# A change to a kernel

A Trainium2 kernel in raw Bass. Each change is traced through the code before it is run; then its result is given, and at the end why.

## The reference

~~~python
import numpy as np
import jax
import jax.numpy as jnp
def _softmax(x, axis=-1):
    return jax.nn.softmax(x, axis=axis)
def _gelu(x):
    return jax.nn.gelu(x, approximate=True)
def _silu(x):
    return jax.nn.silu(x)
def _sigmoid(x):
    return jax.nn.sigmoid(x)
def _layernorm(x, axis=-1, eps=1e-5):
    m = jnp.mean(x, axis=axis, keepdims=True)
    v = jnp.var(x, axis=axis, keepdims=True)
    return (x - m) / jnp.sqrt(v + eps)
def _scatter_add(tgt, idx, src, axis=0):
    return tgt.at[idx].add(src)
def _segment_sum(src, seg, n):
    return jax.ops.segment_sum(src, seg, n)
kernel_name = 'mk_adj_resnorm_d2_adj_64_948a06'
def setup_inputs(seed: int = 0):
    np.random.seed(seed)
    _w = jnp.asarray
    def _rec_inputs():
        import jax
        import jax.numpy as jnp
        _gk = jax.random.key(seed)
        x = -0.006082 + 1.001 * jax.random.normal(jax.random.fold_in(_gk, 1), (128, 128, 64), jnp.float32)
        _w = (1.0 + jnp.arange(128, dtype=jnp.float32)) ** -0.5
        _w = _w / _w.mean()
        _pij = jnp.clip(0.0625 * _w[:, None] * _w[None, :], 0.0, 1.0)
        _a = jax.random.uniform(jax.random.fold_in(_gk, 2), (128, 128, 128)) < _pij
        _a = jnp.logical_or(_a, jnp.swapaxes(_a, -1, -2))
        _a = jnp.logical_or(_a, jnp.eye(128, dtype=bool))
        _af = _a.astype(jnp.float32)
        _af = _af * jax.random.uniform(jax.random.fold_in(_gk, 3), (128, 128, 128), jnp.float32, 0.05, 4.42607)
        adj = _af
        return x, adj
    x, adj = _rec_inputs()
    def _L0_gnn_setup():
        import jax, jax.numpy as jnp
        import numpy as np
        key = jax.random.key(seed)
        ks = jax.random.split(key, 6)
        B, N, F, H, O = (2, 512, 64, 192, 64)
        x = jax.random.normal(ks[0], (B, N, F), dtype=jnp.float32)
        adj = jax.random.normal(ks[1], (B, N, N), dtype=jnp.float32)
        W1 = jax.random.normal(ks[2], (2 * F, H), dtype=jnp.float32) * (1.0 / np.sqrt(2 * F))
        b1 = jax.random.normal(ks[3], (H,), dtype=jnp.float32) * 0.02
        W2 = jax.random.normal(ks[4], (H, O), dtype=jnp.float32) * (1.0 / np.sqrt(H))
        b2 = jax.random.normal(ks[5], (O,), dtype=jnp.float32) * 0.02
        return {'x': x, 'adj': adj, 'W1': W1, 'b1': b1, 'W2': W2, 'b2': b2}
    _L0_gnn_all = _L0_gnn_setup()
    _L0_gnn_in = {k: v for k, v in _L0_gnn_all.items() if k in ('W1', 'b1', 'W2', 'b2', )}
    del _L0_gnn_all
    def _L1_gnn_setup():
        import jax, jax.numpy as jnp
        import numpy as np
        B, N, H = (4, 4096, 64)
        key = jax.random.key(seed)
        ks = jax.random.split(key, 12)
        s = 1.0 / np.sqrt(H)
        h = jax.random.normal(ks[0], (B, N, H), dtype=jnp.float32)
        A = jax.random.uniform(ks[1], (B, N, N), dtype=jnp.float32)
        W1 = jax.random.normal(ks[2], (H, H), dtype=jnp.float32) * s
        b1 = jnp.zeros((H,), dtype=jnp.float32)
        W2 = jax.random.normal(ks[3], (H, H), dtype=jnp.float32) * s
        b2 = jnp.zeros((H,), dtype=jnp.float32)
        W_ih = jax.random.normal(ks[4], (3 * H, H), dtype=jnp.float32) * s
        b_ih = jnp.zeros((3 * H,), dtype=jnp.float32)
        W_hh = jax.random.normal(ks[5], (3 * H, H), dtype=jnp.float32) * s
        b_hh = jnp.zeros((3 * H,), dtype=jnp.float32)
        return {'h': h, 'A': A, 'W1': W1, 'b1': b1, 'W2': W2, 'b2': b2, 'W_ih': W_ih, 'b_ih': b_ih, 'W_hh': W_hh, 'b_hh': b_hh}
    _L1_gnn_all = _L1_gnn_setup()
    _L1_gnn_in = {k: v for k, v in _L1_gnn_all.items() if k in ('W1', 'b1', 'W2', 'b2', 'W_ih', 'b_ih', 'W_hh', 'b_hh', )}
    del _L1_gnn_all
    return {
        "x": x,
        "adj": adj,
        "L0_gnn_W1": _L0_gnn_in["W1"],
        "L0_gnn_b1": _L0_gnn_in["b1"],
        "L0_gnn_W2": _L0_gnn_in["W2"],
        "L0_gnn_b2": _L0_gnn_in["b2"],
        "L1_gnn_W1": _L1_gnn_in["W1"],
        "L1_gnn_b1": _L1_gnn_in["b1"],
        "L1_gnn_W2": _L1_gnn_in["W2"],
        "L1_gnn_b2": _L1_gnn_in["b2"],
        "L1_gnn_W_ih": _L1_gnn_in["W_ih"],
        "L1_gnn_b_ih": _L1_gnn_in["b_ih"],
        "L1_gnn_W_hh": _L1_gnn_in["W_hh"],
        "L1_gnn_b_hh": _L1_gnn_in["b_hh"],
    }
def reference(x, adj, L0_gnn_W1, L0_gnn_b1, L0_gnn_W2, L0_gnn_b2, L1_gnn_W1, L1_gnn_b1, L1_gnn_W2, L1_gnn_b2, L1_gnn_W_ih, L1_gnn_b_ih, L1_gnn_W_hh, L1_gnn_b_hh):
    import jax
    import jax.numpy as jnp
    def _L0_gnn_ref(x, adj, W1, b1, W2, b2):
        import jax, jax.numpy as jnp
        import numpy as np
        F = x.shape[-1]
        mask = (adj > 0.0).astype(x.dtype)
        W1a, W1b = (W1[:F], W1[F:])
        xj_proj = x @ W1a
        diff = x[:, :, None, :] - x[:, None, :, :]
        h = jax.nn.relu(xj_proj[:, :, None, :] + diff @ W1b + b1)
        hm = jnp.einsum('bjkh,bjk->bjh', h, mask)
        deg = jnp.sum(mask, axis=-1)
        return hm @ W2 + deg[..., None] * b2
    def _L1_gnn_ref(h, A, W1, b1, W2, b2, W_ih, b_ih, W_hh, b_hh):
        import jax, jax.numpy as jnp
        import numpy as np
        B, N, H = (4, 4096, 64)
        m = jax.nn.relu(jnp.einsum('bnh,hk->bnk', h, W1) + b1)
        m = jax.nn.relu(jnp.einsum('bnh,hk->bnk', m, W2) + b2)
        msg = jax.nn.relu(jnp.einsum('bij,bjh->bih', A, m))
        gi = jnp.einsum('bnh,gh->bng', msg, W_ih) + b_ih
        gh = jnp.einsum('bnh,gh->bng', h, W_hh) + b_hh
        i_r, i_z, i_n = jnp.split(gi, 3, axis=-1)
        h_r, h_z, h_n = jnp.split(gh, 3, axis=-1)
        r = jax.nn.sigmoid(i_r + h_r)
        z = jax.nn.sigmoid(i_z + h_z)
        n = jnp.tanh(i_n + r * h_n)
        return (1.0 - z) * n + z * h
    x = _layernorm(x + _L0_gnn_ref(x, adj, L0_gnn_W1, L0_gnn_b1, L0_gnn_W2, L0_gnn_b2), axis=-1)
    x = _layernorm(x + _L1_gnn_ref(x, adj, L1_gnn_W1, L1_gnn_b1, L1_gnn_W2, L1_gnn_b2, L1_gnn_W_ih, L1_gnn_b_ih, L1_gnn_W_hh, L1_gnn_b_hh), axis=-1)
    return x
_drawn_inputs = setup_inputs
def setup_inputs(seed=0):
    import zlib
    import numpy as np
    out = dict(_drawn_inputs(seed))
    spreads = {'L1_gnn_b1': (0.0, 0.1),
     'L1_gnn_b2': (0.0, 0.1),
     'L1_gnn_b_ih': (0.0, 0.8),
     'L1_gnn_b_hh': (0.0, 0.8)}
    factors = {'L0_gnn_b1': 3.024}
    for name, (base, spread) in spreads.items():
        noise = np.random.default_rng([zlib.crc32(name.encode()), seed]).standard_normal(out[name].shape)
        drawn = base * np.exp(spread * noise) if base else spread * noise
        out[name] = jnp.asarray(drawn.astype(out[name].dtype))
    for name, factor in factors.items():
        out[name] = (out[name] * factor).astype(out[name].dtype)
    return out
~~~

## The kernel

This version passes the check below. Parts that the changes do not touch are left out, as marked.

~~~python
from contextlib import ExitStack
import numpy as np
import concourse.bass as bass
from concourse import mybir
F32 = mybir.dt.float32
BF16 = mybir.dt.bfloat16
I32 = mybir.dt.int32
ALU = mybir.AluOpType
ACT = mybir.ActivationFunctionType
AX = mybir.AxisListType
NB = 128
N = 128
F = 64
H = 192
GB = 8
NG = NB // GB
PG = GB // 2
NP = NB // 2
# ... lines 19 to 23 left out
CI = 0
CTX = CI + 128
# ... lines 26 to 34 left out
NC = CC1 + 64
def constants():
    c = np.zeros((128, NC), np.float32)
    i = np.arange(128)
    c[:, CI:CI + 128] = np.eye(128)
# ... lines 40 to 52 left out
class Queues:
# ... lines 54 to 58 left out
    def put(self, engine, make, waits=(), done=None, n=1):
        token = None
        if done:
            if done not in self.sems:
                self.sems[done] = self.sem(done)
                self.value[done] = 0
            self.value[done] += n
            token = (done, self.value[done])
        self.lists[engine].append((make, [w for w in waits if w], done, n))
        return token
    def run(self, name, engine):
        seen = {}
        for make, waits, done, n in self.lists[name]:
            need = {}
            for s, v in waits:
# ... lines 74 to 78 left out
            last = make(engine)
            if done:
                last.then_inc(self.sems[done], n)
def build(nc, adj, adjt, xt, w1, w1bt, b1, w2, b2, w1g, b1g, w2g, b2g, wih, bih, whh, bhh, cst, out):
    ctx = ExitStack()
    with ctx:
        def sb(name, shape, dt=F32):
            return ctx.enter_context(nc.sbuf_tensor(name, shape, dt))
        q = Queues(lambda name: ctx.enter_context(nc.semaphore(name)))
        T = {}
        def put(*args, **kw):
            return q.put(*args, **kw)
        def tk(name, i):
            return T.get((name, i))
        cs = sb("cs", [128, NC])
# ... lines 94 to 99 left out
        on3 = sb("on3", [128, 128], BF16)
        wuv = sb("wuv", [128, 2 * H + F])
# ... lines 102 to 110 left out
        br = sb("br", [3, H + F], BF16)
# ... lines 112 to 120 left out
        AT = [sb(f"AT{i}", [128, GB, 128]) for i in range(3)]
        XT = [sb(f"XT{i}", [128, PG, 128]) for i in range(3)]
        M8 = sb("M8", [128, GB, 128], BF16)
        RK = sb("RK", [128, GB, 128], BF16)
        Q8 = [sb(f"Q8{i}", [128, GB, 128], BF16) for i in range(2)]
        CM = sb("CM", [128, GB, NTH])
        NV = sb("NV", [128, GB], BF16)
        N12 = [sb(f"N12{i}", [128, GB], BF16) for i in range(2)]
# ... lines 129 to 135 stand in the diff
        SS = sb("SS", [128, 2, 128], BF16)
        SE = sb("SE", [128, 2, 128], BF16)
        OV = sb("OV", [128, 2, 128], BF16)
        OVF = sb("OVF", [128, 2, 128])
        GS = sb("GS", [128, 512], BF16)
        OK = [sb(f"OK{i}", [128, C1, 512], BF16) for i in range(2)]
        OK0 = [sb(f"OKX{i}", [128, C0 - C1, 256], BF16) for i in range(2)]
        OT = [sb(f"OT{i}", [128, 2, 128]) for i in range(2)]
        UV = [sb(f"UV{i}", [128, 2, H]) for i in range(2)]
# ... lines 145 to 147 left out
        S = [sb(f"S{i}", [128, 2, H]) for i in range(2)]
        Z = sb("Z", [128, 2, H])
        MT = [sb(f"MT{i}", [128, 2, 128]) for i in range(3)]
        ST = sb("ST", [128, 512])
        XR = [sb(f"XR{i}", [128, GB, F]) for i in range(2)]
        X1 = sb("X1", [128, GB, F])
        SQ = sb("SQ", [128, GB, F])
        st = sb("st", [128, 4, GB])
        XG = sb("XG", [128, PG, 128])
        M1 = sb("M1", [128, PG, 128])
        M2 = sb("M2", [128, GB, F])
        MS = sb("MS", [128, PG, 128])
        GR = sb("GR", [128, 512])
        GZ = sb("GZ", [128, 512])
        GN = sb("GN", [128, 512])
        GT = sb("GT", [128, 512])
        fb = sb("fb", [128, 1], BF16)
        fi = sb("fi", [1, 1], I32)
# ... lines 166 to 183 stand in the diff
            t_ms = put("gpsimd", lambda e, t=t: e.memset(t, 0.0), (), "ms")
        t_ms = put("gpsimd", lambda e: e.memset(st[:, 3, :], -0.5), (), "ms")
        t_one = put("gpsimd", lambda e: e.memset(on3[:], 1.0), (), "ones")
        t_c = dma(cs[:], cst, "dc")
        for h in range(2):
            dma(wa[64 * h:64 * h + 64, :], w1[0:F, :], "dw")
            dma(wuv[64 * h:64 * h + 64, H + F:2 * H + F], w1[F:2 * F, :], "dw")
# ... lines 191 to 194 left out
        dma(b2r[:], b2.rearrange("(a n) -> a n", a=1).to_broadcast([3, F]), "dw")
        dma(bs[:, 0, 0:H], b1.rearrange("(a n) -> a n", a=1).to_broadcast([3, H]), "dw")
        t_w = dma(bs[:, 1, 0:F], b2g.rearrange("(a n) -> a n", a=1).to_broadcast([3, F]), "dw")
        def load(g):
            T["A8", g] = dma(A8[g % 2][:], adj[:, g * GB:(g + 1) * GB, :], f"dA{g % 2}", [tk("mask", g - 2)])
            T["XT", g] = dma(XT[g % 3][:], xt[:, g * PG:(g + 1) * PG, :], f"dY{g % 3}",
                             [tk("o0", PG * (g - 3) + PG - 1)])
            T["AT", g] = dma(AT[g % 3][:], adjt[:, g * GB:(g + 1) * GB, :], f"dT{g % 3}",
                             [tk("mt", PG * (g - 3) + PG - 1), tk("msg", g - 3)])
        load(0)
        for h in range(2):
            s = slice(64 * h, 64 * h + 64)
# ... lines 207 to 215 left out
        for d, s in ((idb[:], CI), (trx[:], CTX), (tri[:], CTI), (iot[:], CIO)):
            put("vector", lambda e, d=d, s=s: e.tensor_copy(d, cs[:, s:s + 128]), [t_c], "cb")
        put("vector", lambda e: e.tensor_copy(rst[:], cs[:, CRS:CRS + GB * 128]), [], "cb")
        put("vector", lambda e: e.tensor_copy(mlr[:], cs[0:2, CML:CML + 384]), [], "cb")
        put("vector", lambda e: e.tensor_copy(BDC[:, 0:64], cs[:, CC0:CC0 + 64]), [], "cb")
        t_cb = put("vector", lambda e: e.tensor_copy(BDC[:, 64:128], cs[:, CC1:CC1 + 64]), [], "cb")
        t_wu = put("vector", lambda e: e.tensor_tensor(wuv[:, 0:H], wa[:], wuv[:, H + F:2 * H + F], ALU.add), [t_w], "wu")
        t = put("vector", lambda e: e.tensor_reduce(wst[:, 0:2], w2r[:], AX.X, ALU.add), [t_w], "wc")
        t = put("vector", lambda e: e.scalar_tensor_tensor(
            w2c[:], wst[:, 0:2].unsqueeze(2).to_broadcast([128, 2, F]), -1.0 / F, w2r[:], ALU.mult, ALU.add), [t], "wc")
        t_w2 = t
        t = put("vector", lambda e: e.tensor_reduce(wst[0:3, 2:3], b2r[:], AX.X, ALU.add), [], "wc")
        t = put("vector", lambda e: e.scalar_tensor_tensor(
            bs[:, 0, H:H + F], wst[0:3, 2:3].to_broadcast([3, F]), -1.0 / F, b2r[:], ALU.mult, ALU.add), [t, t_ms], "wc")
        w = [t]
        for i in range(3):
            src = bs if i == 0 else be
            t = put("vector", lambda e, i=i, src=src: e.tensor_copy(bp[:, :, i, :], src[:]), w, "bp")
            if i < 2:
                t = put("vector", lambda e, i=i, src=src: e.tensor_tensor(be[:], src[:], bp[:, :, i, :], ALU.subtract),
                        [t], "bp")
            w = [t]
        for i in range(3):
            sel = cs[0:3, CSL + i:CSL + i + 1]
            if i == 0:
                t = put("vector", lambda e, i=i, sel=sel: e.tensor_scalar(be[:], bp[:, :, i, :], sel, None, ALU.mult),
                        [t_c] + w, "bp")
            else:
                t = put("vector", lambda e, i=i, sel=sel: e.scalar_tensor_tensor(
                    be[:], bp[:, :, i, :], sel, be[:], ALU.mult, ALU.add), [t], "bp")
        put("vector", lambda e: e.tensor_copy(br[:], be[:, 0, :]), [t], "bp")
# ... lines 247 to 253 stand in the diff
                e.matmul(PS[s, b, 0:F], wbt[:, 0, :], w2c[:, 0, :], start=True, stop=False)
                last = e.matmul(PS[s, b, 0:F], wbt[:, 1, :], w2c[:, 1, :], start=False, stop=True)
            return last
# ... lines 257 to 263 stand in the diff
                               [T["A8", g], tk("q8", g - 1)], "mask")
            yield
            T["rk", g] = put("vector", lambda e: e.tensor_tensor_scan(
                RK[:].rearrange("p b n -> p (b n)"), rst[:], M8[:].rearrange("p b n -> p (b n)"), 0.0, ALU.mult, ALU.add),
                [T["mask", g], t_cb, tk("nn", g - 1)], "rk")
            yield
            T["q8", g] = put("vector", lambda e: e.tensor_tensor(Q8[i][:], M8[:], RK[:], ALU.mult),
                             [T["rk", g], tk("gp", PG * (g - 2) + PG - 1)], "q8")
            a = put("vector", lambda e: e.tensor_tensor(
                CM[:], RK[:, :, 127:128].to_broadcast([128, GB, NTH]),
                cs[:, CTH:CTH + NTH].unsqueeze(1).to_broadcast([128, GB, NTH]), ALU.is_gt),
                [T["rk", g]], "cm")
            def red(e):
                with nc.allow_low_precision(reason="counts up to 15"):
                    return e.tensor_reduce(NV[:], CM[:], AX.X, ALU.add)
            a = put("vector", red, [a, tk("off", g - 1)], "nv")
# ... lines 280 to 286 stand in the diff
            T["off", g] = put("tensor", off, [a] + w, "off")
            s = slice(g * GB, (g + 1) * GB)
            t = put("vector", lambda e: e.scalar_tensor_tensor(
                NN[:, s], NV[:], -float(C1), RK[:, :, 127], ALU.mult, ALU.add), [], "nn")
# ... lines 291 to 309 stand in the diff
                put("vector", lambda e, a=a, cc=cc: e.tensor_scalar(SS[:, a, :], iot[:], VO[:, cc:cc + 1], None, ALU.is_ge),
# ... lines 311 to 379 stand in the diff
        count = [0]
        def quad(p, t, r, n):
            i, m = p % 2, count[0]
            count[0] += 1
            def gather(e):
                for a in range(2):
# ... lines 386 to 397 stand in the diff
            elif r == 0:
                dst, w = TA[i][t][:], tk(f"close{t}", p - 2)
            else:
                ring[0] += 1
                k = ring[0]
                dst, w = TR[k % 4][:], tk("add", k - 4)
            T[f"mx{t}", p] = T["m", m] = mx = put("vector", lambda e: e.tensor_tensor(dst, src, u, ALU.max),
                                                  [ga, T["uv" if t else "u", p], w], "max")
            if n == 2 and r:
                T["acc", t, p] = T["add", k] = put("gpsimd", lambda e: e.tensor_tensor(
                    TA[i][t][:], TA[i][t][:], dst, ALU.add), [mx, T.get(("acc", t, p))], "add")
        ring = [0]
        def own(p):
            i, g = p % 2, p // PG
            t = put("vector", lambda e: e.tensor_tensor(S[i][:], TA[i][0][:, :, 0, :], TA[i][0][:, :, 1, :], ALU.add),
                    [T["acc", 0, p], tk("st", p - 2)], "s0")
            T["close0", p] = t
            yield
            t = put("vector", lambda e: e.tensor_tensor(S[i][:], S[i][:], TS[i][:], ALU.add), [t, T["mx0", p]], "s0")
            for a in range(2):
                T["s0", p] = put("vector", lambda e, a=a: e.scalar_tensor_tensor(
                    S[i][:, a, :], RU[i][:, a, :], NN[:, 2 * p + a:2 * p + a + 1], S[i][:, a, :], ALU.mult, ALU.add),
                    [t, T["ru", p], T["nn", g]], "s0")
        def tail(p, dense=False):
            g, j, i = p // PG, p % PG, p % 2
            if not dense:
                yield
# ... lines 425 to 469 stand in the diff
            T["sq"] = a = put("vector", lambda e: e.tensor_reduce(st[:, 1, :], SQ[:], AX.X, ALU.add), [a, T.get("rs")], "ln")
            a = put("vector", lambda e: e.tensor_scalar(st[:, 2, :], st[:, 1, :], F * EPS, None, ALU.add), [a], "ln")
            a = put("gpsimd", lambda e: e.tensor_tensor(st[:, 2, :], st[:, 2, :], st[:, 3, :], ALU.pow), [a, t_ms], "pow")
            yield
            yield
            T[done] = T["rs"] = put("vector", lambda e: e.scalar_tensor_tensor(
                dst, src, F ** 0.5, st[:, 2, :].unsqueeze(2).to_broadcast([128, GB, F]), ALU.mult, ALU.mult), [a], "ln")
        def layer1(g, where=None):
# ... lines 478 to 517 stand in the diff
                    last = e.matmul(PS[s, b, 128 * (k // 2):128 * (k // 2) + 128], M2[:, k, :], AT[g % 3][:, k, :],
# ... lines 519 to 554 stand in the diff
            t = put("gpsimd", lambda e: e.tensor_tensor(GT[:], XGf, GN[:], ALU.subtract), [t], "gd")
            t = put("gpsimd", lambda e: e.tensor_tensor(GT[:], GT[:], GZ[:], ALU.mult), [t, t_z], "gd")
# ... lines 557 to 563 stand in the diff
                                    start=True, stop=True)
                return last
            a = put("tensor", yt, [t] + w, "yt")
# ... lines 567 to 573 stand in the diff
            where = slice(g * GB, (g + 1) * GB) if where is None else where
            T["out", g] = dma(out[:, where, :], YO[:], "out", [T["yo", g]])
        def finish(gen):
            for _ in gen:
                pass
        finish(ranks(0))
        finish(prep(0))
        parts = [(0, r, min(2, C0 - r)) for r in range(0, C0, 2)] + [(1, r, 2) for r in range(0, C1, 2)]
        deep = iter(())
        clock = 0
        for p in range(NP):
            g, j = p // PG, p % PG
            nxt = prep(p + 1) if p + 1 < NP else iter(())
            prv = tail(p - 1) if p else iter(())
            if j == 0 and g and g + 1 < NG:
                load(g + 1)
            if j == 0:
                rk = ranks(g + 1) if g + 1 < NG else iter(())
            for n, (t, r, k) in enumerate(parts):
                quad(p, t, r, k)
                next(prv, 0)
                next(nxt, 0)
                if j == 1:
                    next(rk, 0)
                if t and r == 2:
                    mine = own(p)
                if t and r >= 2:
                    next(mine, 0)
                clock += 1
# ... lines 603 to 625 stand in the diff
                def _(e):
                    q.run("tensor", e)
                @block.vector
                def _(e):
                    q.run("vector", e)
                @block.scalar
                def _(e):
                    q.run("scalar", e)
                @block.gpsimd
                def _(e):
                    q.run("gpsimd", e)
                @block.sync
                def _(e):
                    q.run("sync", e)
                    e.wait_ge(q.sems["out"], q.value["out"])
                    if "flag" in q.sems:
                        e.wait_ge(q.sems["flag"], q.value["flag"])
        emit(q)
        over = nc.values_load(fi[:], min_val=0, max_val=128)
        with nc.If(over > 0):
# ... lines 646 to 652 stand in the diff
                T["AT", 0] = dma(AT[0][:], adjt[:, here, :], "dT")
                T["XT", 0] = dma(XT[0][:], xt[:, bass.ds(gv * PG, PG), :], "dY")
                t_mk = put("vector", lambda e: e.tensor_scalar(A8[0][:], A8[0][:], 0.0, None, ALU.is_gt), [T["A8", 0]], "mask")
                m = 0
# ... lines 657 to 667 stand in the diff
                        for r in range(32):
                            def spread(e, a=a, r=r, m=m):
                                for s in range(4):
                                    k = 4 * r + s
                                    last = e.matmul(PS[:, 2 * (m % 2) + s // 2, 256 * (s % 2):256 * (s % 2) + H],
                                                    cs[:, CI + k:CI + k + 1].to_broadcast([128, 128]), E1[:, a, :],
                                                    start=True, stop=True)
                                return last
                            T["ga", p] = ga = put("tensor", spread, [T["u", p], tk("m", m - 2)], "ga")
                            src = PS[:, 2 * (m % 2):2 * (m % 2) + 2, :].rearrange("p b (s n) -> p (b s) n", s=2)[:, :, 0:H]
                            t = TR[0][:].rearrange("p a s n -> p (a s) n")
                            w = T["m", m] = put("vector", lambda e, t=t, src=src, a=a, p=p: e.tensor_tensor(
                                t, src, UA[p % 3][:, a:a + 1, 0:H].to_broadcast([128, 4, H]), ALU.max), [ga, T["u", p], t_z], "max")
                            w = put("vector", lambda e, t=t, a=a, p=p, r=r: e.tensor_tensor(
                                t, t, A8[0][:, 2 * p + a, 4 * r:4 * r + 4].unsqueeze(2).to_broadcast([128, 4, H]), ALU.mult),
                                [w, t_mk], "md")
                            dst = S[i][:, a, :] if r == 0 else TS[0][:, 0, :]
                            w = put("vector", lambda e, t=t, dst=dst: e.tensor_reduce(
                                dst, t.rearrange("p s n -> p n s"), AX.X, ALU.add), [w, tk("st", p - 2)], "rd")
                            if r:
                                w = put("vector", lambda e, i=i, a=a: e.tensor_tensor(
                                    S[i][:, a, :], S[i][:, a, :], TS[0][:, 0, :], ALU.add), [w], "z")
                            T["s", p] = t_z = w
                            m += 1
                    finish(tail(p, dense=True))
                finish(layer1(0, here))
# ... lines 694 to 697 left out
def kernel(x, adj, L0_gnn_W1, L0_gnn_b1, L0_gnn_W2, L0_gnn_b2, L1_gnn_W1, L1_gnn_b1, L1_gnn_W2, L1_gnn_b2,
           L1_gnn_W_ih, L1_gnn_b_ih, L1_gnn_W_hh, L1_gnn_b_hh):
    import concourse.bacc as _bacc
    from concourse.bass_utils import run_bass_kernel_spmd as _run
# ... lines 702 to 732 left out
~~~

## The check

Each version is built for the chip and then run in the instruction-level simulator with its race detector on. The run must end, and the outputs must be finite and agree with the reference within bounds. A version can fail by a data race, a semaphore race, a deadlock, NaN or inf, wrong values, a read of memory that it has not written, or a refusal by the build. The simulator fills memory that was never written with NaN and refuses most reads of bytes that still belong to an earlier tile.

## Change 1, to the kernel above

~~~diff
--- before.py
+++ after.py
@@ -129,7 +129,7 @@
         VO = sb("VO", [128, NB])
         VE = sb("VE", [128, NB])
         NN = sb("NN", [128, NB])
-        UA = [sb(f"UA{i}", [128, 2, H + F]) for i in range(3)]
+        UA = [sb(f"UA{i}", [128, 2, 2 * H + F]) for i in range(3)]
         RU = [sb(f"RU{i}", [128, 2, H]) for i in range(2)]
         VP = [sb(f"VP{i}", [128, 3, 2, H], BF16) for i in range(2)]
         E1 = sb("E1", [128, 2, H])
@@ -166,18 +166,24 @@
         Y = sb("Y", [128, GB, F])
         YO = sb("YO", [128, GB, F])
         PS = ctx.enter_context(nc.psum_tensor("PS", [128, 8, 512], F32))
-        freed = {}
-        def bank(b, n=1):
-            waits = [w for i in range(n) for w in freed.pop(b + i, [])]
-            for i in range(n):
-                assert (b + i) not in held
-                held.add(b + i)
+        freed = {6: [], 7: []}
+        held = set()
+        def spare(n=1):
+            while len(held) > 2 - n:
+                yield
+        def take(n=1):
+            b = min(x for x in (6, 7) if x not in held)
+            if n == 1 and turn[0] % 2 and not held:
+                b = 7
+            turn[0] += 1
+            waits = [w for i in range(n) for w in freed[b + i]]
+            held.update(range(b, b + n))
             return b, waits
-        def free(b, tokens, n=1):
+        turn = [0]
+        def release(b, token, n=1):
             for i in range(n):
                 held.remove(b + i)
-                freed[b + i] = list(tokens)
-        held = set()
+                freed[b + i] = [token]
         def dma(dst, src, done, waits=()):
             return put("sync", lambda e: e.dma_start(dst, src), waits, done, 16)
         for t in (BD1[:], BD2[:], BI[:], BH[:], wbt[:], w2r[:], bs[:]):
@@ -247,7 +253,7 @@
         t_b = put("vector", lambda e: e.tensor_copy(
             br2[:], be[:, 1, 0:F].unsqueeze(1).to_broadcast([3, GB, F])), [], "bp")
         t_gb = put("vector", lambda e: e.tensor_tensor(gbs[:], gb[:, 0:2], gb[:, 3:5], ALU.add), [t_g], "gbs")
-        b, w = bank(6)
+        b, w = take()
         def ww(e, b=b):
             for h in range(2):
                 s = slice(64 * h, 64 * h + 64)
@@ -257,7 +263,7 @@
         t_ww = put("tensor", ww, [t_w, t_w2] + w, "ww")
         t_wb = put("vector", lambda e, b=b: e.tensor_scalar(wuv[:, H:H + F], PS[:, b, 0:F], -1.0, None, ALU.mult),
                    [t_ww], "wb")
-        free(b, [t_wb])
+        release(b, t_wb)
         def ranks(g):
             i = g % 2
             T["mask", g] = put("vector", lambda e: e.tensor_scalar(M8[:], A8[i][:], 0.0, None, ALU.is_gt),
@@ -280,7 +286,8 @@
             yield
             T["n12", g] = put("vector", lambda e: e.tensor_scalar(N12[i][:], NV[:], float(C1), None, ALU.mult),
                               [a, tk("gp", PG * (g - 2) + PG - 1)], "n12")
-            b, w = bank(6)
+            yield from spare()
+            b, w = take()
             def off(e, b=b):
                 e.matmul(PS[:, b, 0:GB], trx[:], NV[:], start=True, stop=True)
                 return e.matmul(PS[:, b, GB:2 * GB], tri[:], NV[:], start=True, stop=True)
@@ -291,19 +298,14 @@
             T["nn", g] = put("vector", lambda e: e.tensor_scalar(NN[:, s], NN[:, s], -float(C0), None, ALU.add), [t], "nn")
             put("vector", lambda e: e.tensor_copy(VO[:, s], PS[:, b, 0:GB]), [T["off", g]], "vo")
             T["vo", g] = put("vector", lambda e: e.tensor_copy(VE[:, s], PS[:, b, GB:2 * GB]), [], "vo")
-            free(b, [T["vo", g]])
-        def products(e, x, p):
-            for a in range(2):
-                s = slice(64 * a, 64 * a + 64)
-                e.matmul(PS[:, 4 + a, 0:2 * H + F], x[s, p % PG, :], wuv[s, :], start=True, stop=False)
-            for a in range(2):
-                last = e.matmul(PS[:, 4 + a, 0:H + F], on3[0:3, :], br[:], start=False, stop=True)
-            return last
+            release(b, T["vo", g])
+        def products(e, x, p, a):
+            s = slice(64 * a, 64 * a + 64)
+            e.matmul(PS[:, 6 + a, 0:2 * H + F], x[s, p % PG, :], wuv[s, :], start=True, stop=False)
+            return e.matmul(PS[:, 6 + a, 0:H + F], on3[0:3, :], br[:], start=False, stop=True)
         def prep(p):
             g, j, i = p // PG, p % PG, p % 2
             gi = g % 2
-            b, w = bank(4, 2)
-            T["uvp", p] = put("tensor", lambda e: products(e, XT[g % 3], p), [T["XT", g], t_wu, t_wb, t_b, t_one] + w, "uvp")
             s2 = slice(2 * j, 2 * j + 2)
             for a in range(2):
                 cc = 2 * p + a
@@ -311,69 +313,71 @@
                     [T["vo", g], t_cb, tk("ov", p - 1)], "ss")
                 T["ss", p] = put("vector", lambda e, a=a, cc=cc: e.tensor_scalar(
                     SE[:, a, :], iot[:], VE[:, cc:cc + 1], None, ALU.is_ge), [tk("gp", p - 1)], "ss")
-            T["mt", p] = put("gpsimd", lambda e: e.tensor_scalar(MT[p % 3][:], AT[g % 3][:, s2, :], 0.0, None, ALU.is_gt),
-                             [T["AT", g], tk("o0", p - 3)], "mt")
-            yield
-            T["v1", p] = put("scalar", lambda e: e.activation(VP[i][:, 0, :, :], PS[:, 4:6, H + F:2 * H + F], ACT.Copy),
-                             [T["uvp", p], tk("ga", p - 2)], "v1")
+            t = put("scalar", lambda e: e.activation(MT[p % 3][:], AT[g % 3][:, s2, :], ACT.Sign),
+                    [T["AT", g], tk("o0", p - 3)], "mt")
+            T["mt", p] = put("scalar", lambda e: e.activation(MT[p % 3][:], MT[p % 3][:], ACT.Relu), [t], "mt")
+            yield
+            yield from spare(2)
+            _, w = take(2)
+            t = put("tensor", lambda e: products(e, XT[g % 3], p, 0), [T["XT", g], t_wu, t_wb, t_b, t_one] + w, "uvp")
             T["ov", p] = put("vector", lambda e: e.tensor_tensor(OV[:], SS[:], SE[:], ALU.subtract),
-                             [T["ss", p], tk("gp", p - 1), tk("ovf", p - 1), tk("ot", p - 1)], "ov")
-            T["u", p] = put("scalar", lambda e: e.activation(UA[p % 3][:], PS[:, 4:6, 0:H + F], ACT.Copy),
-                            [tk("mx0", p - 3), tk("o0", p - 3)], "u")
-            T["ru", p] = put("scalar", lambda e: e.activation(RU[i][:], PS[:, 4:6, 0:H], ACT.Relu), [tk("s0", p - 2)], "ru")
-            yield
-            T["e1", p] = put("vector", lambda e: e.tensor_tensor(E1[:], PS[:, 4:6, H + F:2 * H + F], VP[i][:, 0, :, :], ALU.subtract),
-                             [T["ru", p], tk("v3", p - 1)], "e1")
+                             [T["ss", p], tk("gp", p - 1), tk("ovf", p - 1)], "ov")
+            yield
+            t = put("tensor", lambda e: products(e, XT[g % 3], p, 1), [], "uvp")
+            put("scalar", lambda e: e.activation(UA[p % 3][:], PS[:, 6:8, 0:2 * H + F], ACT.Copy),
+                [t, tk("mx0", p - 3), tk("o0", p - 3), tk("e1", p - 3)], "u")
+            T["v1", p] = T["u", p] = put("scalar", lambda e: e.activation(
+                VP[i][:, 0, :, :], PS[:, 6:8, H + F:2 * H + F], ACT.Copy), [tk("ga", p - 2)], "u")
+            release(6, T["u", p], 2)
             T["ovf", p] = put("scalar", lambda e: e.activation(OVF[:], OV[:], ACT.Copy),
                               [T["ov", p], tk("uvv", p - 1)], "ovf")
-            free(4, [T["e1", p]], 2)
-            yield
-            T["v2", p] = put("scalar", lambda e: e.activation(VP[i][:, 1, :, :], E1[:], ACT.Copy), [T["e1", p]], "v2")
-            _, wg = bank(4)
-            _, wt = bank(5)
+            yield
+            T["e1", p] = put("vector", lambda e: e.tensor_tensor(
+                E1[:], UA[p % 3][:, :, H + F:2 * H + F], VP[i][:, 0, :, :], ALU.subtract), [T["u", p], tk("v3", p - 1)], "e1")
+            T["ru", p] = put("scalar", lambda e: e.activation(RU[i][:], UA[p % 3][:, :, 0:H], ACT.Relu),
+                             [T["u", p], tk("s0", p - 2)], "ru")
+            yield from spare(2)
+            _, w = take(2)
             def gp(e):
-                o = PS[:, 4, 0:256]
+                o = PS[:, 6, 0:256]
                 e.matmul(o, mlr[0:2, 0:128], mlr[0:2, 128:384], start=True, stop=False)
                 for a in range(2):
-                    oa = PS[:, 4, 128 * a:128 * a + 128]
+                    oa = PS[:, 6, 128 * a:128 * a + 128]
                     e.matmul(oa, Q8[gi][:, 2 * j + a, :], OV[:, a, :], start=False, stop=False)
-                    last = e.matmul(oa, N12[gi][:, 2 * j + a:2 * j + a + 1].to_broadcast([128, 128]), SE[:, a, :],
-                                    start=False, stop=(a == 1))
-                return last
-            T["gp", p] = put("tensor", gp, [T["q8", g], T["n12", g], T["ov", p]] + wg, "gp")
-            pt = PS[:, 5, 0:256].bitcast(BF16)
-            def ot(e):
+                    e.matmul(oa, N12[gi][:, 2 * j + a:2 * j + a + 1].to_broadcast([128, 128]), SE[:, a, :],
+                             start=False, stop=(a == 1))
                 for a in range(2):
                     e.transpose(pt[:, 128 * a:128 * a + 128], Q8[gi][:, 2 * j + a, :], idb[:])
                 for a in range(2):
                     last = e.transpose(pt[:, 256 + 128 * a:384 + 128 * a], OV[:, a, :], idb[:])
                 return last
-            T["ot", p] = T["gp", p] = put("tensor", ot, wt, "ot")
+            pt = PS[:, 7, 0:256].bitcast(BF16)
+            T["gp", p] = put("tensor", gp, [T["q8", g], T["n12", g], T["ov", p]] + w, "gp")
+            put("scalar", lambda e: e.activation(GS[:, 0:256], pt[:, 0:256], ACT.Copy), [T["gp", p], tk("ok", p - 1)], "gs")
+            T["gs", p] = put("scalar", lambda e: e.activation(GS[:, 256:512], PS[:, 6, 0:256], ACT.Copy), [], "gs")
+            T["otc", p] = put("scalar", lambda e: e.activation(
+                OT[i][:].rearrange("p k n -> p (k n)"), pt[:, 256:512], ACT.Copy), [tk("seg", p - 2)], "gs")
+            release(6, T["otc", p], 2)
+            T["v2", p] = put("scalar", lambda e: e.activation(VP[i][:, 1, :, :], E1[:], ACT.Copy), [T["e1", p]], "v2")
             yield
             T["v3", p] = put("gpsimd", lambda e: e.tensor_tensor(VP[i][:, 2, :, :], E1[:], VP[i][:, 1, :, :], ALU.subtract),
                              [T["v2", p]], "v3")
-            put("scalar", lambda e: e.activation(GS[:, 0:256], pt[:, 0:256], ACT.Copy), [T["ot", p], tk("ok", p - 1)], "gs")
-            T["gs", p] = put("scalar", lambda e: e.activation(GS[:, 256:512], PS[:, 4, 0:256], ACT.Copy), [], "gs")
-            free(4, [T["gs", p]])
-            T["otc", p] = put("scalar", lambda e: e.activation(
-                OT[i][:].rearrange("p k n -> p (k n)"), pt[:, 256:512], ACT.Copy), [tk("seg", p - 2)], "otc")
-            free(5, [T["otc", p]])
-            yield
-            _, w = bank(4)
+            yield from spare()
+            b, w = take()
             def uvv(e):
                 for a in range(2):
-                    last = e.matmul(PS[:, 4, 256 * a:256 * a + H], OVF[:, a, :], UA[p % 3][:, a, 0:H], start=True, stop=True)
+                    last = e.matmul(PS[:, b, 256 * a:256 * a + H], OVF[:, a, :], UA[p % 3][:, a, 0:H], start=True, stop=True)
                 return last
             T["uvv", p] = put("tensor", uvv, [T["ovf", p], T["u", p]] + w, "uvv")
+            T["uv", p] = put("scalar", lambda e: e.activation(
+                UV[i][:], PS[:, b, :].rearrange("p (k n) -> p k n", k=2)[:, :, 0:H], ACT.Copy),
+                [T["uvv", p], tk("mx1", p - 2)], "uv")
+            release(b, T["uv", p])
             for r in range(C1):
                 T["ok", p] = put("vector", lambda e, r=r: e.tensor_scalar(OK[i][:, r, :], GS[:], float(r + 1), None, ALU.is_equal),
                                  [T["gs", p], tk("ga", p - 2)], "ok")
                 if r % 4 == 3:
                     yield
-            T["uv", p] = put("scalar", lambda e: e.activation(
-                UV[i][:], PS[:, 4, :].rearrange("p (k n) -> p k n", k=2)[:, :, 0:H], ACT.Copy),
-                [T["uvv", p], tk("mx1", p - 2)], "uv")
-            free(4, [T["uv", p]])
             for r in range(C1, C0):
                 T["ok", p] = put("vector", lambda e, r=r: e.tensor_scalar(
                     OK0[i][:, r - C1, :], GS[:, 0:256], float(r + 1), None, ALU.is_equal), [], "ok")
@@ -386,12 +390,12 @@
                     for s in range(n):
                         k = 256 * t + 128 * a
                         lhs = OK[i][:, r + s, k:k + 128] if r + s < C1 else OK0[i][:, r + s - C1, k:k + 128]
-                        o = PS[:, 2 * (m % 2) + a, 256 * s:256 * s + H]
+                        o = PS[:, 2 * (m % 3) + a, 256 * s:256 * s + H]
                         for c in range(3):
                             last = e.matmul(o, lhs, VP[i][:, c, a, :], start=(c == 0), stop=(c == 2))
                 return last
-            T["ga", p] = ga = put("tensor", gather, [T["ok", p], T["v1", p], T["v2", p], T["v3", p], tk("m", m - 2)], "ga")
-            src = PS[:, 2 * (m % 2):2 * (m % 2) + 2, :].rearrange("p b (s n) -> p b s n", s=2)[:, :, 0:n, 0:H]
+            T["ga", p] = ga = put("tensor", gather, [T["ok", p], T["v1", p], T["v2", p], T["v3", p], tk("m", m - 3)], "ga")
+            src = PS[:, 2 * (m % 3):2 * (m % 3) + 2, :].rearrange("p b (s n) -> p b s n", s=2)[:, :, 0:n, 0:H]
             u = (UV[i] if t else UA[p % 3])[:, :, 0:H].unsqueeze(2).to_broadcast([128, 2, n, H])
             if n == 1:
                 dst, w = TS[i][:].unsqueeze(2), tk("s0", p - 2)
@@ -425,45 +429,46 @@
                 T["close1", p] = t = put("vector", lambda e: e.tensor_tensor(
                     Z[:], TA[i][1][:, :, 0, :], TA[i][1][:, :, 1, :], ALU.add), [T["acc", 1, p], tk("seg", p - 1)], "z")
                 yield
-                b, w = bank(6)
+                yield from spare()
+                b, w = take()
                 def seg(e):
                     for a in range(2):
-                        last = e.matmul(PS[:, 6, 256 * a:256 * a + H], OT[i][:, a, :], Z[:, a, :], start=True, stop=True)
+                        last = e.matmul(PS[:, b, 256 * a:256 * a + H], OT[i][:, a, :], Z[:, a, :], start=True, stop=True)
                     return last
                 T["seg", p] = t = put("tensor", seg, [t, T["otc", p]] + w, "seg")
                 yield
                 T["s", p] = put("vector", lambda e: e.tensor_tensor(
-                    S[i][:], S[i][:], PS[:, 6, :].rearrange("p (k n) -> p k n", k=2)[:, :, 0:H], ALU.add),
+                    S[i][:], S[i][:], PS[:, b, :].rearrange("p (k n) -> p k n", k=2)[:, :, 0:H], ALU.add),
                     [t, T["s0", p]], "s")
-                free(6, [T["s", p]])
+                release(b, T["s", p])
                 yield
-            b, w = bank(6)
-            def stp(e):
+            yield from spare()
+            b, w = take()
+            def stp(e, b=b):
                 for a in range(2):
-                    e.transpose(PS[:, 6, 128 * a:128 * a + 128], S[i][:, a, 0:128], cs[:, CI:CI + 128])
-                    last = e.transpose(PS[0:64, 6, 256 + 128 * a:384 + 128 * a], S[i][:, a, 128:H], cs[:, CI:CI + 128])
+                    e.transpose(PS[:, b, 128 * a:128 * a + 128], S[i][:, a, 0:128], cs[:, CI:CI + 128])
+                    last = e.transpose(PS[0:64, b, 256 + 128 * a:384 + 128 * a], S[i][:, a, 128:H], cs[:, CI:CI + 128])
                 return last
             T["st", p] = put("tensor", stp, [T["s", p], t_c] + w, "st")
-            yield
-            put("scalar", lambda e: e.activation(ST[:, 0:256], PS[:, 6, 0:256], ACT.Copy), [T["st", p], tk("o0", p - 1)], "stc")
-            T["stc", p] = put("scalar", lambda e: e.activation(ST[0:64, 256:512], PS[0:64, 6, 256:512], ACT.Copy), [], "stc")
-            free(6, [T["stc", p]])
-            yield
-            b, w = bank(6)
-            def o0(e):
+            put("scalar", lambda e, b=b: e.activation(ST[:, 0:256], PS[:, b, 0:256], ACT.Copy), [T["st", p], tk("o0", p - 1)], "stc")
+            T["stc", p] = put("scalar", lambda e, b=b: e.activation(ST[0:64, 256:512], PS[0:64, b, 256:512], ACT.Copy), [], "stc")
+            release(b, T["stc", p])
+            yield
+            yield from spare()
+            b, w = take()
+            def o0(e, b=b):
                 for a in range(2):
-                    o = PS[:, 6, 64 * a:64 * a + 64]
+                    o = PS[:, b, 64 * a:64 * a + 64]
                     e.matmul(o, XT[g % 3][:, j, :], BDC[:, 64 * a:64 * a + 64], start=True, stop=False)
                     e.matmul(o, MT[p % 3][:, a, :], UA[p % 3][:, a, H:H + F], start=False, stop=False)
                     e.matmul(o, ST[:, 128 * a:128 * a + 128], w2c[:, 0, :], start=False, stop=False)
                     last = e.matmul(o, ST[0:64, 256 + 128 * a:384 + 128 * a], w2c[0:64, 1, :], start=False, stop=True)
                 return last
             T["o0", p] = put("tensor", o0, [T["stc", p], T["mt", p], T["u", p], t_w2, t_cb] + w, "o0")
-            yield
-            T["xr", p] = put("scalar", lambda e: e.activation(
-                XR[g % 2][:, 2 * j:2 * j + 2, :].rearrange("p a n -> p (a n)"), PS[:, 6, 0:128], ACT.Copy),
+            T["xr", p] = put("scalar", lambda e, b=b: e.activation(
+                XR[g % 2][:, 2 * j:2 * j + 2, :].rearrange("p a n -> p (a n)"), PS[:, b, 0:128], ACT.Copy),
                 [T["o0", p], tk("x1", g - 2)], "xr")
-            free(6, [T["xr", p]])
+            release(b, T["xr", p])
         def norm(src, dst, waits, done):
             a = put("scalar", lambda e: e.activation(SQ[:], src, ACT.Square), waits + [T.get("sq")], "sq")
             yield
@@ -478,40 +483,41 @@
             for _ in norm(XR[g % 2][:], X1[:], [T["xr", PG * g + PG - 1], tk("y", g - 1)], ("x1", g)):
                 yield
             yield
-            b, w = bank(7)
+            yield from spare()
+            b, w = take()
             def xg(e, b=b):
                 for k in range(PG):
                     last = e.transpose(PS[:, b, 128 * k:128 * k + 128],
                                        X1[:, 2 * k:2 * k + 2, :].rearrange("p a n -> p (a n)"), cs[:, CI:CI + 128])
                 return last
             a = put("tensor", xg, [T["x1", g], t_c] + w, "xg")
-            yield
             XGf = XG[:].rearrange("p k n -> p (k n)")
             T["xgc", g] = put("scalar", lambda e, b=b: e.activation(XGf, PS[:, b, :], ACT.Copy),
                               [a, tk("h", g - 1)], "xgc")
-            free(b, [T["xgc", g]])
-            yield
-            b, w = bank(7)
+            release(b, T["xgc", g])
+            yield
+            yield from spare()
+            b, w = take()
             a = put("tensor", lambda e, b=b: e.matmul(PS[:, b, :], BD1[:], XGf, start=True, stop=True),
                     [T["xgc", g], t_g] + w, "m1")
-            yield
             a = put("scalar", lambda e, b=b: e.activation(M1[:].rearrange("p k n -> p (k n)"), PS[:, b, :], ACT.Relu,
                                                           bias=gb[:, 6:7]), [a, t_g], "m1c")
-            free(b, [a])
-            yield
-            b, w = bank(7)
+            release(b, a)
+            yield
+            yield from spare()
+            b, w = take()
             def m2(e, b=b):
                 e.matmul(PS[:, b, :], on3[0:3, :], br2[:].rearrange("p b n -> p (b n)"), start=True, stop=False)
                 for k in range(PG):
                     last = e.matmul(PS[:, b, 128 * k:128 * k + 128], M1[:, k, :], BD2[:], start=False, stop=(k == PG - 1))
                 return last
             a = put("tensor", m2, [a] + w, "m2")
-            yield
             a = put("scalar", lambda e, b=b: e.activation(M2[:].rearrange("p b n -> p (b n)"), PS[:, b, :], ACT.Relu),
                     [a], "m2c")
-            free(b, [a])
-            yield
-            b, w = bank(7)
+            release(b, a)
+            yield
+            yield from spare()
+            b, w = take()
             def msg(e, b=b):
                 for k in range(GB):
                     s = slice(64 * (k % 2), 64 * (k % 2) + 64)
@@ -519,36 +525,37 @@
                                     start=True, stop=True)
                 return last
             T["msg", g] = put("tensor", msg, [a, T["AT", g]] + w, "msg")
-            yield
             MSf = MS[:].rearrange("p k n -> p (k n)")
             t_m = put("scalar", lambda e, b=b: e.activation(MSf, PS[:, b, :], ACT.Relu), [T["msg", g]], "msc")
-            free(b, [t_m])
+            release(b, t_m)
             yield
             for k, dst in ((0, GR), (1, GZ)):
-                b, w = bank(7)
+                yield from spare()
+                b, w = take()
                 def gate(e, b=b, k=k):
                     e.matmul(PS[:, b, :], BH[:, k, :], XGf, start=True, stop=False)
                     return e.matmul(PS[:, b, :], BI[:, k, :], MSf, start=False, stop=True)
                 a = put("tensor", gate, [t_m] + w, "gate")
-                yield
                 a = put("scalar", lambda e, b=b, dst=dst, k=k: e.activation(dst[:], PS[:, b, :], ACT.Sigmoid,
                                                                             bias=gbs[:, k:k + 1]), [a, t_gb], "sig")
-                free(b, [a])
+                release(b, a)
                 if k == 0:
                     t_r = a
                 else:
                     t_z = a
-            b, w = bank(7)
+            yield from spare()
+            b, w = take()
             a = put("tensor", lambda e, b=b: e.matmul(PS[:, b, :], BH[:, 2, :], XGf, start=True, stop=True), w, "gate")
             yield
             t = put("vector", lambda e, b=b: e.scalar_tensor_tensor(GT[:], PS[:, b, :], gb[:, 5:6], GR[:], ALU.add, ALU.mult),
                     [a, t_r, t_g], "gt")
-            free(b, [t])
-            b, w = bank(7)
+            release(b, t)
+            yield from spare()
+            b, w = take()
             a = put("tensor", lambda e, b=b: e.matmul(PS[:, b, :], BI[:, 2, :], MSf, start=True, stop=True), w, "gate")
             yield
             t = put("vector", lambda e, b=b: e.tensor_tensor(GT[:], PS[:, b, :], GT[:], ALU.add), [a, t], "gt")
-            free(b, [t])
+            release(b, t)
             yield
             t = put("scalar", lambda e: e.activation(GN[:], GT[:], ACT.Tanh, bias=gb[:, 2:3]), [t], "tanh")
             yield
@@ -557,7 +564,8 @@
             yield
             t = T["h", g] = put("gpsimd", lambda e: e.tensor_tensor(GT[:], GT[:], GN[:], ALU.add), [t], "h")
             yield
-            b, w = bank(7)
+            yield from spare()
+            b, w = take()
             def yt(e, b=b):
                 for k in range(PG):
                     last = e.matmul(PS[:, b, 128 * k:128 * k + 128], GT[:, 128 * k:128 * k + 128], BDC[:],
@@ -567,7 +575,7 @@
             yield
             T["y", g] = put("vector", lambda e, b=b: e.tensor_tensor(
                 Y[:].rearrange("p b n -> p (b n)"), PS[:, b, :], X1[:].rearrange("p b n -> p (b n)"), ALU.add), [a], "y")
-            free(b, [T["y", g]])
+            release(b, T["y", g])
             yield
             for _ in norm(Y[:], YO[:], [T["y", g], tk("out", g - 1)], ("yo", g)):
                 yield
@@ -603,23 +611,18 @@
                 if j and (clock % 4):
                     next(deep, 0)
             finish(mine)
-            finish(prv)
-            finish(nxt)
-            if j == 1:
-                finish(rk)
+            left = [prv, nxt] + ([rk] if j == 1 else []) + ([deep] if j else [])
+            while any([next(c, 0) is None for c in left[:2 + (j == 1) + 2 * (j == 3)]]):
+                pass
             if j == 0 and g:
                 deep = layer1(g - 1)
-            if j == 3:
-                finish(deep)
         finish(tail(NP - 1))
         finish(layer1(NG - 1))
         a = put("vector", lambda e: e.tensor_reduce(st[:, 0, 0:1], VE[:], AX.X, ALU.max),
                 [T["vo", NG - 1], T["yo", NG - 1]], "flag")
         a = put("vector", lambda e: e.tensor_scalar(fb[:], st[:, 0, 0:1], float(LIMIT), None, ALU.is_gt), [a], "flag")
-        _, w = bank(6)
-        a = put("tensor", lambda e: e.matmul(PS[0:1, 6, 0:1], fb[:], on3[:, 0:1], start=True, stop=True), [a] + w, "fsum")
+        a = put("tensor", lambda e: e.matmul(PS[0:1, 6, 0:1], fb[:], on3[:, 0:1], start=True, stop=True), [a] + freed[6], "fsum")
         a = put("vector", lambda e: e.tensor_copy(fi[:], PS[0:1, 6, 0:1]), [a], "flag")
-        free(6, [a])
         def emit(q):
             with nc.Block() as block:
                 @block.tensor
@@ -646,7 +649,7 @@
             with nc.Fori(0, NG) as gv:
                 q = Queues(lambda name: ctx.enter_context(nc.semaphore("g_" + name)))
                 T.clear()
-                freed.clear()
+                freed.update({6: [], 7: []})
                 t_one = t_wu = t_b = t_wb = t_c = t_g = t_gb = t_ms = t_w2 = t_cb = None
                 here = bass.ds(gv * GB, GB)
                 T["A8", 0] = dma(A8[0][:], adj[:, here, :], "dA")
@@ -657,11 +660,13 @@
                 t_z = None
                 for p in range(PG):
                     i = p % 2
-                    a = put("tensor", lambda e, p=p: products(e, XT[0], p), [T["XT", 0], tk("u", p - 1)], "uvp")
-                    put("scalar", lambda e, p=p: e.activation(UA[p % 3][:], PS[:, 4:6, 0:H + F], ACT.Copy),
+                    a = put("tensor", lambda e, p=p: (products(e, XT[0], p, 0), products(e, XT[0], p, 1))[1],
+                            [T["XT", 0], tk("u", p - 1)] + freed[6] + freed[7], "uvp")
+                    put("scalar", lambda e, p=p: e.activation(UA[p % 3][:, :, 0:H + F], PS[:, 6:8, 0:H + F], ACT.Copy),
                         [a, tk("s", p - 3), tk("o0", p - 3)], "u")
-                    T["u", p] = put("scalar", lambda e: e.activation(E1[:], PS[:, 4:6, H + F:2 * H + F], ACT.Copy),
+                    T["u", p] = put("scalar", lambda e: e.activation(E1[:], PS[:, 6:8, H + F:2 * H + F], ACT.Copy),
                                     [tk("ga", p - 1)], "u")
+                    freed.update({6: [T["u", p]], 7: [T["u", p]]})
                     T["mt", p] = put("gpsimd", lambda e, p=p: e.tensor_scalar(
                         MT[p % 3][:], AT[0][:, 2 * p:2 * p + 2, :], 0.0, None, ALU.is_gt), [T["AT", 0], tk("o0", p - 3)], "mt")
                     for a in range(2):
~~~

### Trace

1. Hunks in order.
   - `UA` grows from `H + F` to `2 * H + F` columns, three buffers.
   - `bank`/`free` become `spare`/`take`/`release` over PSUM banks 6 and 7, with a parity counter `turn`.
   - `ww` and `off` take a dynamic bank.
   - `products` handles one half at a time in bank `6 + a`.
   - `prep`: MT by Sign then Relu on ScalarE; UA and VP copied from banks 6:8; `e1` and `ru` read UA; `gp` and the transposes are merged in banks 6 and 7; `uvv` uses `b`.
   - `quad` rotates over `m % 3`, banks 0 to 5.
   - `tail`: `seg`, `stp`, `o0` use `b`. `layer1` uses `take()` throughout.
   - The driver's finish loop, the flag matmul's waits and the fallback's products change.

2. UA: each buffer has 2 * 448 fp32 = 3584 bytes against 2048, so the growth is 4608 bytes over three. The total cannot be formed, because allocations are left out. The first 256 columns keep their meaning. Columns `H + F:2 * H + F` are written by the full ScalarE copy before `e1` reads them behind `T["u", p]`. The next writer, three pairs on, waits for `tk("e1", p - 3)`, and its `mx0` and `o0` waits remain. Closed.

3. Split products: half 0 writes bank 6 and half 1 bank 7. Half 1 has no waits, but it follows half 0 on TensorE, whose matmuls start and complete in program order by the Trainium skill's TensorE page. `take(2)` keeps both banks held until `release(6, T["u", p], 2)`. The last ScalarE reader of those banks is the VP copy, which carries that token. Each bias matmul follows the start=True matmul of its own bank. Closed.

4. `gp`: bank 6 holds the counts and bank 7 the bf16 transposes. ScalarE reads both after `T["gp", p]`, and the release carries the last copy. VectorE reads neither. `ov` drops the separate `ot` wait, but its `gp` wait now follows the transposes in the merged instruction group. Closed.

5. MT: Sign gives -1, 0 or 1, Relu gives 0 or 1, the same mask as is_gt 0. Relu waits on Sign's token. The operands are SBUF on ScalarE, which is legal.

6. `quad`: m = 0, 1, 2, 3 gives banks 0-1, 2-3, 4-5, 0-1. The wait `tk("m", m - 3)` is on the max that read the same pair. Banks 4 and 5 have no other user now. The fallback keeps m % 2, banks 0 to 3. Closed.

7. Can the build loop for ever in `spare`? In the j == 2 finishing loop `deep` is not advanced. It can hold one bank there (the `BH[:, 2]` gate). One-bank requests then still succeed. Only `take(2)` would stall, and `prep` reaches its last `take(2)` around its fourth advance. The number of parts depends on C0 and C1, left out, so this is only a remote possibility.

8. Which bank does each deferred closure use? `put` stores `make`, and `q.run` calls it at `emit(q)`, after the generators ended. A closure without `b=b` reads the generator frame's last `b`. In `ranks`, `b` is assigned once. In `prep`, only `uvv` assigns `b`, the others assign `_`. Both are harmless. In `layer1`, the bank users bind `b=b`.

9. `tail` assigns `b` three times. `stp`, its copies, `o0` and `xr` bind `b=b`. But `def seg(e)` writes `PS[:, b, 256 * a:256 * a + H]` unbound, and the lambda of `T["s", p]` reads `PS[:, b, :]` unbound. Both therefore use `o0`'s bank, while the waits and `release(b, T["s", p])` belong to the bank taken for `seg`. Do the two differ?

10. First trips of `turn`. `ww` takes 6 (turn 1), `ranks(0)` takes 7 (2), prep(0) two pairs (4) and `uvv` 6 (5), prep(1) two pairs (7) and `uvv` 7 (8). At p = 1, tail(0), prep(2) and ranks(1) interleave:
    - part 1: prep takes both (9);
    - part 2: tail yields in `spare`, prep releases;
    - part 3: `seg` takes 7 (10) and holds it; `off` takes 6 (11) and releases it;
    - part 4: `T["s", 0]` is put, 7 released, `gp` takes both (12);
    - part 5: `stp` takes 6 (13), `uvv` 7 (14);
    - part 6: `o0` takes 6 (15).
    So seg(0) was reserved in 7 but runs in 6.

11. Effect there: TensorE runs seg(0) in bank 6 and then `off`, which overwrites columns 0:16 of bank 6. VectorE copies `off` first and then adds bank 6 to S. The order is fixed by the wait on `off`, so this pair is no race, but columns 0 to 15 of S[0][:, 0] receive offsets instead of segment sums. That alone gives wrong values.

12. Middle trips. At p = 2, start 15: pair 16, seg 6 (17), gp 18, stp 6 (19), uvv 7 (20), o0 6. They agree. In general seg and o0 agree unless an odd number of takes beyond those of `gp`, `stp` and `uvv` falls between them. At p = 5, `off` is again one extra: seg reserves 6, `off` takes 7, o0 takes 7, so the fault recurs.

13. From g = 1, `deep` runs layer1 on parts with `clock % 4` nonzero, taking a bank on nearly every advance in its middle, and two when gate 1 is followed by the candidate gate. Odd counts between `seg` and `o0` are then common. Take `seg` reserved in 6 with layer1's `xg`, `m1` or `m2` taking 7 while it is held, and `o0` ending in 7. Seg actually writes 7, TensorE goes on to the layer1 matmul in bank 7, whose waits come from `freed[7]` and do not contain `T["s", p]`. VectorE reads bank 7 for S, and that read's own wait list names `seg` and `T["s0", p]`. That list does not name the layer1 matmul.

14. The mirror case: layer1 uses a bank after `u` was released and before `seg` is taken. Seg then waits for the other bank's token and writes into a bank that ScalarE may still be reading. The PSUM page of the Trainium skill describes two engines on one bank and quadrant as a collision. Exact alignment depends on the part count, left out, but `NG` is 16 and three pairs per group overlap layer1.

15. The remainder: `fsum` waits on `freed[6]` and T["yo"], and its read is on VectorE behind it. The fallback has no `seg`, since it runs with dense=True, and it carries `freed[6] + freed[7]`. No new fault.

16. Forecast: the late-bound `b` in `seg` and in its reader certainly misdirects seg(0) and damages values. Those are compared only after the run, while the unordered accesses in steps 13 and 14 are met during it, very likely in the early groups. A data race is expected first, with wrong values as the alternative should the alignments never coincide.

Verdict before the run: it fails with a data race (chance of passing: 4 in 100).

### Result

The version gave wrong values.

~~~text
output 0 (128, 128, 64): relative error 3.145e-01 (under 2e-2 is asked for); farthest at (32, 112, 20): -2.9437708854675293 for 1.7658625841140747
~~~

## Trying a fix

Steps 9 to 12 found this fault: `seg` and the `T["s", p]` reader look up `b` after `o0` rebinds it. Segment sums meet another bank's contents, which explains relative error 3.145e-01 and the far element -2.94 for 1.77. Both closures must keep the bank taken for `seg`.

~~~diff
--- before.py
+++ after.py
@@ -432,5 +432,5 @@
                 yield from spare()
                 b, w = take()
-                def seg(e):
+                def seg(e, b=b):
                     for a in range(2):
                         last = e.matmul(PS[:, b, 256 * a:256 * a + H], OT[i][:, a, :], Z[:, a, :], start=True, stop=True)
@@ -438,5 +438,5 @@
                 T["seg", p] = t = put("tensor", seg, [t, T["otc", p]] + w, "seg")
                 yield
-                T["s", p] = put("vector", lambda e: e.tensor_tensor(
+                T["s", p] = put("vector", lambda e, b=b: e.tensor_tensor(
                     S[i][:], S[i][:], PS[:, b, :].rearrange("p (k n) -> p k n", k=2)[:, :, 0:H], ALU.add),
                     [t, T["s0", p]], "s")
~~~

Both accesses now use the bank whose earlier tokens `seg` waits for and whose release carries `T["s", p]`. The other printed closures bind `b` or stand in generators that assign it once. The order of takes, the waits and the space are unchanged, so the build still ends. The failed run reported no race, so a missing token elsewhere is unlikely. What remains is a second numeric slip hidden behind this error. Chance of passing: 93 in 100.

The patched version passed the check.

The passing run confirms that the two bindings are enough under this check; the patched version was not run on a chip. It cures the fault: write, read, waits and release now name one bank. It adds no wait, gives up no overlap and keeps the whole change. The run does not show whether the accesses of steps 13 and 14 could ever have met. The printed code shows no other place to mend.

## Why change 1 failed

`q.put` only stores the lambdas, and `q.run` calls them at `emit(q)`, after the generators have ended; an unbound name then gives its last value. This is Python's late binding together with the kernel's own queue, so the rule comes from the code. Before the change `seg`, its reader and `o0` all named the literal bank 6, so a rebound `b` could not move them. The wrong bank numbers are fixed in the emitted instructions, so a chip would compute wrong sums too (not run).

The trace in hindsight. Step 16 went wrong. Steps 8 to 11 had found the cause, and step 11 had shown that its one fully worked overlap is ordered and "alone gives wrong values". Step 16 nevertheless ranked the "unordered accesses in steps 13 and 14" first as "very likely".

Step 13 worked out no part in which `layer1` takes a bank between `seg` and `T["s", p]`. It said "Odd counts between `seg` and `o0` are then common". The printed code shows `seg` held for about one part, near index 3 of a pair's parts. At `j == 1`, `deep` is then still inside `norm`, before `xg`. A later meeting depends on the part count. The run reported no race.

Step 12's claim for `p` = 5, "o0 takes 7", leaves out that `xg` may take a bank before `o0` and flip `turn`; it is not established. Its general rule of odd counts holds only where no bank is held at the two takes: with one bank held, `take` returns the other whatever `turn` is. Step 13 also miscounts `layer1`: with the yields gone from the gate loop, both gates and the `BH[:, 2]` gate can take a bank in one advance, which makes three takes, not two. Step 7 names only the `BH[:, 2]` gate as a bank held over a yield; the `BI[:, 2]` gate and `yt` hold one as well. The possible race of steps 13 and 14 is absent from the patched version, since it rests on the same unbound `b`.

To carry over. When a fixed bank index becomes a variable that a generator reassigns, check that every stored closure binds it. Then work out for one concrete overlap whether other waits order it, before forecasting a race over wrong values.
